# A change to a kernel

A Trainium2 kernel in raw Bass. Each change is traced through the code before it is run; then its result is given, and at the end why.

## The inputs

From the reference program:

~~~python
kernel_name = 'mk_conv_attn_hybrid_d2_conv_nchw512_r2_d289b2'
~~~

The reference program's inputs, by name, type and shape:

~~~text
x: float32 [8, 256, 32, 32]
L0_conv_norm_w: float32 [256]
L0_conv_norm_b: float32 [256]
L0_conv_qkv_w: float32 [768, 256]
L0_conv_qkv_b: float32 [768]
L0_conv_proj_w: float32 [256, 256]
L0_conv_proj_b: float32 [256]
L1_attn_W_K: float32 [256, 256]
L1_attn_b_K: float32 [256]
L1_attn_W_Q: float32 [256, 256]
L1_attn_b_Q: float32 [256]
L1_attn_W_V: float32 [256, 256]
L1_attn_b_V: float32 [256]
L1_attn_W_O: float32 [256, 256]
L1_attn_b_O: float32 [256]
L1_ffn_expert_sel: float32 [32, 256]
L1_ffn_keys: float32 [32, 256, 64]
L1_ffn_values: float32 [32, 64, 256]
~~~

## The kernel

This version passes the check below. Parts that the changes do not touch are left out, as marked.

~~~python
from contextlib import ExitStack
import numpy as np
import concourse.bass as bass
from concourse import mybir
ACT = mybir.ActivationFunctionType
ALU = mybir.AluOpType
AX_X = mybir.AxisListType.X
F32 = mybir.dt.float32
F32R = mybir.dt.float32r
BF16 = mybir.dt.bfloat16
P = 128
HALF = 512
HEADS_PER_GROUP = 4
MASKED = -1.0e30
def spread(main, side):
    out, done = [], 0
    for n, step in enumerate(main):
        out.append(step)
        upto = len(side) * (n + 1) // len(main)
        out += side[done:upto]
        done = upto
    return out
class Steps:
    def __init__(self, tiles, halves, channel_tiles, expert_tiles):
        self.tiles, self.halves, self.groups, self.experts = tiles, halves, channel_tiles, expert_tiles
    def qk(self, st, g, halves=None):
        out = []
        for hf in range(self.halves) if halves is None else halves:
            out += [("qk", st, g, "q", hf), ("qk", st, g, "k", hf), ("stack", st, g, hf)]
# ... lines 30 to 70 stand in the diff
LINKS = {"gn": 11, "norm": 1, "lna": 1, "lnb": 5, "logits": 5}
N_CONSTS = 15
def events(steps):
    kinds = {}
    def add(kind, key):
        kinds.setdefault(kind, {})[key] = len(kinds.get(kind, {})) + 1
    turn = {"one": 0, "two": 0}
# ... lines 78 to 80 left out
    for s in steps:
        kind = s[0]
        add(kind, s)
        if kind in ("gn", "qk", "v", "out", "lna", "lnb", "logits", "turn", "up"):
# ... lines 85 to 88 left out
        if kind in ("top", "row"):
            use("two", s)
        if kind in ("norm", "down"):
# ... lines 92 to 107 stand in the diff
    PH = HALF // P
    G = HEADS_PER_GROUP
    HD = P // G
    MID = 3 * HD
    ET = E * H // P
    EPT = P // H
# ... lines 114 to 120 stand in the diff
    EVENTS = {name: events(steps) for name, steps in SECTIONS.items()}
    class Section:
        def __init__(self, name, it=None):
# ... lines 124 to 127 left out
        def value(self, kind, n):
            before = {"first": [], "head": ["first"], "body": ["first", "head"], "last": ["first", "head"]}
            n += sum(self.total(b, kind) for b in before[self.name])
            if self.name == "body":
                return (self.it - 1) * self.total("body", kind) + n
            if self.name == "last":
                return (B - 1) * self.total("body", kind) + n
            return n
        def wait(self, eng, semaphore, kind, n, each=1):
            value = self.value(kind, n)
            if isinstance(value, int) and value <= 0:
                return
            if self.name == "body" and n + self.total("first", kind) + self.total("head", kind) <= 0:
                assert kind == "up"
                return
            eng.wait_ge(semaphore, value * each)
        def bank(self, u):
            return next((b, self.no[b][u]) for b in ("one0", "one1", "two0", "two1") if u in self.no.get(b, {}))
    def cols(st, i):
        return P * (i + 1) if st else T
    def first(st, hf, k):
# ... lines 149 to 154 stand in the diff
        def sb(name, shape, dt=F32):
            return ctx.enter_context(nc.sbuf_tensor(name, shape, dt))
        def sem(name):
            return ctx.enter_context(nc.semaphore(name))
        w_hi = sb("w_hi", [P, 8, CT, C], F32R)
        w_lo = sb("w_lo", [P, 8, CT, C], F32R)
        bias = sb("bias", [P, 8, CT])
# ... lines 162 to 167 left out
        mask_kq = sb("mask_kq", [P, P], BF16)
        mean_w = sb("mean_w", [P, P])
        block_w = sb("block_w", [P, P])
# ... lines 171 to 196 stand in the diff
        rtmp = squares[:, 0, :]
        w_tok = squares[:, 0, 0:TT * E].rearrange("p (i e) -> p i e", e=E)
        rest = squares[:, 1, 0:TT * (E + 8)].rearrange("p (i e) -> p i e", e=E + 8)
        gated = probs[:, 0, :, :]
        gate_bc = probs[:, 1, :, :]
        ps_two = ctx.enter_context(nc.psum_tensor("ps_two", [P, 2, T], F32))
# ... lines 203 to 208 stand in the diff
        weights_hi = sem("weights_hi")
        weights_lo = sem("weights_lo")
        x_loaded = sem("x_loaded")
        bank_full = {b: sem(f"{b}_full") for b in ("one0", "one1", "two0", "two1")}
        bank_read = {b: sem(f"{b}_read") for b in ("one0", "one1", "two0", "two1")}
        squared_read = sem("squared_read")
        offsets = sem("offsets")
        linked = sem("linked")
# ... lines 217 to 233 stand in the diff
        sel_exp = sem("sel_exp")
        gates = sem("gates")
        gates_out = sem("gates_out")
# ... lines 237 to 243 stand in the diff
            emit(Section("first"), None)
            emit(Section("head"), 0)
            with eng.Fori(1, B) as it:
                emit(Section("body", it), it)
            emit(Section("last"), B)
        block = ctx.enter_context(nc.Block())
        @block.sync
        def _(sp):
            sp.dma_start(x_in[:, :, :], x[0].rearrange("(k p) t -> p k t", p=P)).then_inc(x_loaded, 16)
            sp.dma_start(probs[:, :, :, :].rearrange("p a g t -> p (a g t)"),
                         mats.rearrange("p m k c -> p (m k c)")).then_inc(weights_in, 16)
            sp.dma_start(bias[:, :, :], vecs).then_inc(weights_in, 16)
            sp.dma_start(gnw[:, :, :], norm_wb).then_inc(weights_in, 16)
            sp.dma_start(sel_w[:, :, :], sel_t).then_inc(weights_in, 16)
            def emit(sec, it):
                def hold(semaphore, kind, n, each=1):
                    sec.wait(sp, semaphore, kind, n, each)
                    sp.sem_inc(passed, 1)
# ... lines 262 to 332 stand in the diff
            pool.memset(ident_bf[:], 0.0).then_inc(consts, 1)
            pool.memset(minus_bf[:], 0.0).then_inc(consts, 1)
# ... lines 335 to 337 left out
            pool.memset(mean_w[:], 1.0 / C).then_inc(consts, 1)
# ... lines 339 to 350 left out
                               channel_multiplier=1).then_inc(consts, 1)
            pool.wait_ge(consts, 14)
# ... lines 353 to 358 stand in the diff
                (lh, ll), (rh, rl) = lhs, rhs
                pe.matmul(acc, lh, rh, start=start, stop=False)
                pe.matmul(acc, lh, rl, start=False, stop=False)
                return pe.matmul(acc, ll, rh, start=False, stop=stop)
            def parts(m, k, lo, hi):
                return w_hi[:, m, k, lo:hi], w_lo[:, m, k, lo:hi]
            def acts(k, lo, hi):
                return act_hi[:, k, lo:hi], act_lo[:, k, lo:hi]
            def emit(sec, it):
                def bank(u):
                    b, n = sec.bank(u)
                    sec.wait(pe, bank_read[b], b, n - 1)
                    return (ps_one if b[:3] == "one" else ps_two)[:, int(b[3]), :]
                def filled(mm, u):
                    mm.then_inc(bank_full[sec.bank(u)[0]], 1)
# ... lines 374 to 379 stand in the diff
                    n = 2 if wide else G
# ... lines 381 to 390 stand in the diff
                                  probs[:, sec.no["mix"][s] % 2, j, a:HALF],
                                  start=(k == 0), stop=(k == last_tile(st, hf)))
                def sums(s):
                    _, st, g, hf, k, _ = s
                    a = first(st, hf, k)
                    for j in range(G):
                        mm = pe.matmul(ps_acc[HD * j:HD * j + HD, 1, a:HALF], ones32[:],
                                       probs[:, sec.no["mix"][s] % 2, j, a:HALF],
                                       start=(k == 0), stop=(k == last_tile(st, hf)))
                    mm.then_inc(mixed, 1)
                def times_down(hf, j):
                    m = hf * ET + j
                    read(("up", hf, j))
                    if j == 0:
                        sec.wait(pe, acc_read, "acc", sec.no["acc"][("down", hf)] - 1)
# ... lines 406 to 408 left out
                    mm.then_inc(downed, 1)
                for s in sec.steps:
                    kind = s[0]
                    if kind == "gn":
                        sec.wait(pe, gn_stats, "gn", sec.no["gn"][s])
                        filled(pe.matmul(bank(s)[:, 0:2 * CT], block_w[:],
                                         small[:, 0, :, :].rearrange("p k s -> p (k s)"),
# ... lines 416 to 423 stand in the diff
                        for k in range(CT):
                            mm = split(acc, parts(m, k, P * g, P * g + P),
                                       acts(k, HALF * hf, HALF * hf + HALF), k == 0, k == CT - 1)
                        filled(mm, s)
                    elif kind == "v":
                        _, st, n = s
                        acc = bank(s)
                        for i in range(2):
                            at = (2 * n + i) * P
                            for k in range(CT):
                                mm = split(acc[:, C * i:C * i + C], acts(k, at, at + P),
                                           parts(4 * st + 2, k, 0, C), k == 0, k == CT - 1)
# ... lines 436 to 444 stand in the diff
                            c1 = min(c0 + HALF, n_keys)
                            diag = st == 1 and c1 == n_keys
                            mm = pe.matmul(acc[:, c0:c1], q_st[0:MID, g, j, P * i:P * i + P],
                                           k_st[0:MID, g, j, c0:c1], start=True, stop=not diag)
                            if diag:
# ... lines 450 to 467 stand in the diff
                        for n in range(G // per):
                            if n == G // per // 2 and k > 0:
# ... lines 470 to 472 left out
                            for j in range(per * n, per * n + per):
                                at = acc[:, HALF * (j % per):HALF * (j % per) + HALF]
# ... lines 475 to 479 left out
                            filled(mm, u)
                        if k > 0:
# ... lines 482 to 493 stand in the diff
                                       acts(k, HALF * hf, HALF * hf + HALF), k == 0, k == CT - 1)
                        filled(mm, s)
                    elif kind == "lna":
                        _, ln, hf = s
# ... lines 498 to 503 left out
                    elif kind == "lnb":
                        sec.wait(pe, squared, "lnb", sec.no["lnb"][s])
# ... lines 506 to 517 left out
                    elif kind == "turn":
                        sec.wait(pe, gates, "logits", 0)
# ... lines 520 to 524 left out
                        filled(mm, s)
                    elif kind == "up":
# ... lines 527 to 533 stand in the diff
                                           start=(k == 0), stop=(k == CT - 1))
                        filled(mm, s)
# ... lines 536 to 545 left out
        def _(act):
# ... lines 547 to 551 left out
            def emit(sec, it):
# ... lines 553 to 556 left out
                def read(u):
                    b, n = sec.bank(u)
                    sec.wait(act, bank_read[b], b, n)
                def done(ins, u):
                    ins.then_inc(bank_read[sec.bank(u)[0]], 1)
# ... lines 562 to 566 left out
                for s in sec.steps:
                    kind = s[0]
                    if kind == "gn":
                        gn_seen += 1
                        sec.wait(act, gn_var, "gn", gn_seen)
# ... lines 572 to 604 stand in the diff
                        _, st, g, hf, k, wide = s
                        a = first(st, hf, k)
                        n = sec.no["mix"][s]
                        sec.wait(act, mixed, "mix", n - 2)
                        if n <= 2 and sec.name == "body":
                            sec.wait(act, acc_read, "acc", sec.no["acc"][("down", NH - 1)])
                        per = 2 if wide else 1
                        for i in range(G // per):
                            acc = full(s + (i,)).rearrange("p (g t) -> p g t", g=per)
                            done(act.activation(probs[:, n % 2, per * i:per * i + per, a:HALF], acc[:, :, a:HALF],
# ... lines 615 to 621 stand in the diff
                        _, ln, hf = s
                        read(s)
                        n = lnb_seen
                        sec.wait(act, squared_read, "lnb", n)
                        act.activation(squares[:, :, :], xn[:, :, half(hf)], ACT.Square).then_inc(squared, 1)
                    elif kind == "lnb":
                        _, ln, hf = s
                        lnb_seen += 1
                        read(s)
                        sec.wait(act, xn_ready, "lnb", lnb_seen - 1)
                        inverse_root(rstd[:], var_sb[:],
                                     sec.value("gn", gn_seen) + sec.value("lnb", lnb_seen), ln_root)
                        if ln == 0:
                            sec.wait(act, xn_ready, "lnb", lnb_seen)
                            act.copy(act_hi[:, :, half(hf)], xn[:, :, half(hf)]).then_inc(acts_hi, 1)
# ... lines 637 to 641 left out
        def _(dve):
# ... lines 643 to 653 left out
            def emit(sec, it):
# ... lines 655 to 658 left out
                def read(u):
                    b, n = sec.bank(u)
                    sec.wait(dve, bank_read[b], b, n)
                def done(ins, u):
                    ins.then_inc(bank_read[sec.bank(u)[0]], 1)
                links = [0]
                def link(ins):
                    links[0] += 1
                    ins.then_inc(linked, 1)
                    sec.wait(dve, linked, "link", links[0])
# ... lines 669 to 673 left out
                for s in sec.steps:
                    kind = s[0]
                    if kind == "gn":
# ... lines 677 to 683 left out
                        for k in range(CT):
                            ins = dve.bn_aggr(mv[:, k, :], st6[:, k, :, :].rearrange("p h s -> p (h s)"))
# ... lines 686 to 696 left out
                        dve.tensor_scalar(small[:, 4, :, 0], small[:, 3, :, 1], 1e-5, None,
                                          ALU.add).then_inc(gn_var, 1)
                        sec.wait(dve, gn_root, "gn", n)
                        refine(small[:, 5, :, 0], small[:, 4, :, 0], small[:, 5, :, 1])
                        link(dve.tensor_tensor(small[:, 6, :, 0], small[:, 5, :, 0], gnw[:, 0, :], ALU.mult))
                        dve.tensor_tensor(small[:, 6, :, 1], small[:, 2, :, 0], small[:, 6, :, 0],
                                          ALU.mult).then_inc(linked, 1)
                        links[0] += 1
                        sec.wait(dve, linked, "link", links[0])
# ... lines 706 to 743 stand in the diff
                                                 op0=ALU.add, op1=ALU.subtract).then_inc(att_lo, 1)
                    elif kind == "out":
                        _, st, hf, ct = s
# ... lines 747 to 753 stand in the diff
                    elif kind == "lna":
                        _, ln, hf = s
# ... lines 756 to 760 left out
                    elif kind == "lnb":
                        _, ln, hf = s
# ... lines 763 to 766 left out
                        sec.wait(dve, ln_root, "lnb", n)
# ... lines 768 to 776 left out
                    elif kind == "logits":
# ... lines 778 to 781 left out
                        for i in range(TT):
                            ins = dve.max(top8[:, i, :], pad_sel[:, i, 0:E])
                        link(ins)
                        link(dve.memset(top8[:, :, 2:8], -1.0))
                        dve.sem_inc(passed, 1)
                        for i in range(TT):
                            ins = dve.match_replace(rest[:, i, :], top8[:, i, :], pad_sel[:, i, :], 0.0)
# ... lines 789 to 793 left out
                    elif kind == "up":
                        _, hf, j = s
# ... lines 796 to 802 stand in the diff
                    elif kind == "down":
                        hf = s[1]
                        sec.wait(dve, downed, "up", (hf + 1) * ET)
                        dve.tensor_tensor(x_res[:, 0, half(hf)], ps_acc[:, 0, :], x_res[:, 0, half(hf)], ALU.add)
                        dve.tensor_tensor(x_res[:, 1, half(hf)], ps_acc[:, 1, :], x_res[:, 1, half(hf)],
                                          ALU.add).then_inc(acc_read, 1)
# ... lines 809 to 812 left out
def kernel(**inputs):
# ... lines 814 to 816 left out
    B, C, Hh, Ww = a["x"].shape
    T = Hh * Ww
    CT = C // P
# ... lines 820 to 823 left out
    mats = [qkv[:, n].reshape(C, C).T for n in range(3)] + [a["L0_conv_proj_w"].T]
    mats += [a["L1_attn_W_" + n] for n in "QKVO"]
    vecs = [qkv_b[:, n].reshape(C) for n in range(3)] + [a["L0_conv_proj_b"]]
    vecs += [a["L1_attn_b_" + n] for n in "QKVO"]
    keys = a["L1_ffn_keys"]
    E, _, H = keys.shape
    ET = E * H // P
    def by_partition(m):
        return np.moveaxis(m.reshape(m.shape[:-1] + (CT, P)), -1, 0)
    arrays = {
        "x_in_dram": a["x"].reshape(B, C, T),
        "mats_dram": np.stack(mats).reshape(8, CT, P, C).transpose(2, 0, 1, 3),
# ... lines 836 to 843 stand in the diff
    args = [nc.dram_tensor(n, v.shape, mybir.dt.from_np(v.dtype), kind="ExternalInput").ap()
            for n, v in arrays.items()]
    out = nc.dram_tensor("out_dram", (B, C, T), F32, kind="ExternalOutput").ap()
    w_dram = nc.dram_tensor("gates_dram", (E, T), F32, kind="Internal").ap()
# ... lines 848 to 850 left out
~~~

## The check

Each version is built for the chip and then run in the instruction-level simulator with its race detector on. The run must end, and the outputs must be finite and agree with the reference within bounds. A version can fail by a data race, a semaphore race, a deadlock, NaN or inf, wrong values, a read of memory that it has not written, or a refusal by the build. The simulator fills memory that was never written with NaN and refuses most reads of bytes that still belong to an earlier tile.

## Change 1, to the kernel above

~~~diff
--- before.py
+++ after.py
@@ -30,41 +30,50 @@
         return out
     def v(self, st):
         return [("v", st, n) for n in range(self.tiles // 2)]
-    def top(self, st, g):
+    def top(self, st, g, hf):
+        per_half = self.tiles // self.halves
         out = []
         for j in range(HEADS_PER_GROUP):
-            out += [("top", st, g, j, i) for i in range(self.tiles)] + [("row", st, g, j)]
+            out += [("top", st, g, j, i) for i in range(per_half * hf, per_half * (hf + 1))] + [("row", st, g, j, hf)]
         return out
-    def mix(self, st, g, hf, wide):
+    def mix(self, st, g, hf, wide, late=()):
         last = self.tiles // self.halves * (hf + 1) if st else self.tiles
-        return [("mix", st, g, hf, k, wide) for k in range(last)] + [("norm", st, g, hf)]
+        steps = [("mix", st, g, hf, k, wide) for k in range(last)]
+        return steps[:2] + list(late) + steps[2:] + [("norm", st, g, hf)]
     def out(self, st, hf):
         return [("out", st, hf, ct) for ct in range(self.groups)]
     def first(self):
-        return [("gn",), ("split",)] + self.qk(0, 0)
+        return [("gn",), ("split", 0), ("split", 1)] + self.qk(0, 0) + self.v(0)[:2]
     def experts_of(self, tops):
         ups = [("up", hf, j) for hf in range(self.halves) for j in range(self.experts)]
-        cut = self.experts
         steps = spread(ups, tops) if tops else ups
-        at = steps.index(("up", 0, cut - 1)) + 1
+        at = steps.index(("up", 0, self.experts - 1)) + 1
         return steps[:at] + [("down", 0)] + steps[at:] + [("down", 1)]
     def batch(self, experts):
-        tops = self.top(0, 0) + self.top(0, 1)
+        tops = self.top(0, 0, 0) + self.top(0, 0, 1) + self.top(0, 1, 0) + self.top(0, 1, 1)
+        steps = self.v(0)[2:] + self.qk(0, 1)
         if experts:
-            steps = [("turn",)] + self.v(0) + self.qk(0, 1) + tops[:4] + self.experts_of(tops[4:])
+            steps += tops[:10] + [("turn",)] + tops[10:14] + self.experts_of(tops[14:])
         else:
-            steps = self.v(0) + spread(self.top(0, 0), self.qk(0, 1)) + self.top(0, 1)
-        steps += self.mix(0, 0, 0, True) + self.mix(0, 0, 1, True) + self.mix(0, 1, 0, True)
-        steps += spread(self.mix(0, 1, 1, True)[:-1],
-                        self.out(0, 0) + [("lna", 0, 0), ("lnb", 0, 0)] + self.qk(1, 0, [0]))
-        steps += [("norm", 0, 1, 1)] + self.out(0, 1) + [("lna", 0, 1), ("lnb", 0, 1)] + self.qk(1, 0, [1])
-        steps += self.v(1)[:2] + spread(self.top(1, 0), self.v(1)[2:] + self.qk(1, 1))
-        steps += spread(self.mix(1, 0, 0, False) + self.mix(1, 0, 1, False), self.top(1, 1))
-        steps += spread(self.mix(1, 1, 0, True), [("gn",)])
-        steps += spread(self.mix(1, 1, 1, True)[:-1], self.out(1, 0) + [("lna", 1, 0), ("lnb", 1, 0)])
-        steps += [("norm", 1, 1, 1)] + self.out(1, 1)
-        ahead = self.qk(0, 0)
-        steps += [("split",), ("lna", 1, 1)] + ahead[:3] + [("lnb", 1, 1)] + ahead[3:] + [("logits",)]
+            steps += tops
+        steps += self.mix(0, 0, 0, True)
+        steps += self.mix(0, 0, 1, True, [("fin", 0, 0, 0)])
+        steps += self.mix(0, 1, 0, True, [("fin", 0, 0, 1)])
+        main = self.mix(0, 1, 1, True, [("fin", 0, 1, 0)] + self.out(0, 0))[:-1]
+        side = [("lna", 0, 0), ("lnb", 0, 0)] + self.qk(1, 0, [0]) + self.top(1, 0, 0)
+        side = side[:15] + self.v(1)[:2] + side[15:]
+        steps += main[:5] + spread(main[5:], side) + [("norm", 0, 1, 1)]
+        steps += self.qk(1, 1, [0]) + [("fin", 0, 1, 1)] + self.out(0, 1) + [("lna", 0, 1)]
+        main = self.mix(1, 0, 0, False)
+        steps += spread(main[:2], self.top(1, 1, 0)) + [("lnb", 0, 1)] + main[2:]
+        steps += self.qk(1, 0, [1]) + [("fin", 1, 0, 0)] + self.v(1)[2:] + self.qk(1, 1, [1])
+        steps += spread(self.mix(1, 1, 0, False), self.top(1, 0, 1))
+        steps += spread(self.mix(1, 0, 1, False, [("fin", 1, 1, 0)]), self.top(1, 1, 1))
+        main = self.mix(1, 1, 1, True, [("fin", 1, 0, 1), ("gn",)] + self.out(1, 0))[:-1]
+        side = [("lna", 1, 0), ("lnb", 1, 0), ("split", 0)] + self.qk(0, 0, [0])
+        steps += main[:5] + spread(main[5:], side) + [("norm", 1, 1, 1), ("fin", 1, 1, 1)] + self.out(1, 1)
+        v, ahead = self.v(0)[:2], self.qk(0, 0, [1])
+        steps += [("lna", 1, 1), v[0], ("split", 1), ("lnb", 1, 1), v[1]] + ahead + [("logits",)]
         return steps
     def last(self):
         return [("turn",)] + self.experts_of([])
@@ -92,16 +101,15 @@
             add("acc", s)
         if kind == "split" or kind == "lnb" and s[1] == 0:
             add("acts", s)
-        if kind == "stack" and s[3] == 0:
-            add(f"stacks{s[2]}", s[:3])
-            add("stacks", s[:3])
+        if kind == "stack":
+            add(f"stacks{s[2]}{s[3]}", s[:3])
         for n in range(LINKS.get(kind, 0)):
             add("link", s + (n,))
     return kinds
-def kernel_body(nc: bass.Bass, x, mats, vecs, norm_wb, sel_t, keys_t, values, out, w_dram):
+def kernel_body(nc: bass.Bass, x, mats, vecs, norm_wb, sel_t, experts, out, w_dram):
     B, C, T = x.shape
     E = sel_t.shape[2]
-    H = values.shape[0] // E
+    H = experts.shape[0] * P // E
     CT = C // P
     NH = T // HALF
     TT = T // P
@@ -114,7 +122,7 @@
     RING = 4
     SCALE = float(HD) ** -0.5
     NORM_GROUP = C // 32
-    STACK = 16 * 6 * NH
+    STACK = 16 * 3
     assert NH == 2 and ET * NH % RING == 0
     plan = Steps(TT, NH, CT, ET)
     SECTIONS = {"first": plan.first(), "head": plan.batch(False), "body": plan.batch(True), "last": plan.last()}
@@ -149,6 +157,9 @@
         return max(0, P * (k - PH * hf)) if st else 0
     def last_tile(st, hf):
         return (PH * (hf + 1) if st else TT) - 1
+    def last_mix(sec, s):
+        _, st, g, hf = s
+        return next(m for m in sec.no["mix"] if m[1:5] == (st, g, hf, last_tile(st, hf)))
     def half(hf):
         return slice(HALF * hf, HALF * hf + HALF)
     with ExitStack() as ctx:
@@ -171,26 +182,27 @@
         ones32 = sb("ones32", [P, HD])
         x_in = sb("x_in", [P, CT, T])
         x_res = sb("x_res", [P, CT, T])
-        xg = sb("xg", [P, CT, T])
+        xt = sb("xt", [P, CT, HALF])
         xn = sb("xn", [P, CT, T])
         act_hi = sb("act_hi", [P, CT, T], F32R)
         act_lo = sb("act_lo", [P, CT, T], F32R)
-        nat_hi = sb("nat_hi", [P, 2, T], F32R)
-        nat_lo = sb("nat_lo", [P, 2, T], F32R)
-        q_st = sb("q_st", [P, CT, G, T], F32R)
-        k_st = sb("k_st", [P, CT, G, T], F32R)
+        nat = sb("nat", [P, 4, T], F32R)
+        stacks = sb("stacks", [P, 2, CT, G, T], F32R)
+        q_st, k_st = stacks[:, 0, :, :, :], stacks[:, 1, :, :, :]
         v_sb = sb("v_sb", [P, TT, C])
         probs = sb("probs", [P, 2, G, HALF])
         squares = sb("squares", [P, CT, HALF])
         tops = sb("tops", [P, G, TT], BF16)
         rsum = sb("rsum", [P, HALF])
+        o_sb = sb("o_sb", [P, HALF])
         var_sb = sb("var_sb", [P, HALF])
         rstd = sb("rstd", [P, HALF])
         st6 = sb("st6", [P, CT, NH, 6])
         mv = sb("mv", [P, CT, 2])
         small = sb("small", [P, 8, CT, 2])
-        keys_sb = sb("keys_sb", [P, RING, CT, P])
-        vals_sb = sb("vals_sb", [P, RING, C])
+        expert_sb = sb("expert_sb", [P, RING, CT * P + C])
+        keys_sb = expert_sb[:, :, 0:CT * P].rearrange("p r (k c) -> p r k c", k=CT)
+        vals_sb = expert_sb[:, :, CT * P:CT * P + C]
         pad_sel = sb("pad_sel", [P, TT, E + 8])
         top8 = sb("top8", [P, TT, 8])
         w_turn = sb("w_turn", [P, NH, P])
@@ -203,6 +215,7 @@
         ps_one = ctx.enter_context(nc.psum_tensor("ps_one", [P, 2, HALF], F32))
         ps_acc = ctx.enter_context(nc.psum_tensor("ps_acc", [P, 2, HALF], F32))
         passed = sem("passed")
+        passed_too = sem("passed_too")
         consts = sem("consts")
         fills = sem("fills")
         weights_in = sem("weights_in")
@@ -217,17 +230,20 @@
         gn_stats = sem("gn_stats")
         gn_var = sem("gn_var")
         gn_root = sem("gn_root")
-        xg_ready = sem("xg_ready")
+        xt_ready = sem("xt_ready")
         logged = sem("logged")
         ln_root = sem("ln_root")
         xn_ready = sem("xn_ready")
         acts_hi = sem("acts_hi")
         acts_lo = sem("acts_lo")
         nat_hi_ready = sem("nat_hi_ready")
-        stacked = [[sem(f"stacked{g}_{j}") for j in range(G)] for g in range(CT)]
+        stacked = [[[sem(f"stacked{g}_{hf}_{j}") for j in range(G)] for hf in range(NH)] for g in range(CT)]
+        v_ready = sem("v_ready")
         row_ready = sem("row_ready")
         mixed = sem("mixed")
         acc_read = sem("acc_read")
+        out_read = sem("out_read")
+        att_ready = sem("att_ready")
         att_hi = sem("att_hi")
         att_lo = sem("att_lo")
         squared = sem("squared")
@@ -237,7 +253,7 @@
         gate_in = [sem(f"gate_in{n}") for n in range(RING)]
         expert_in = [sem(f"expert_in{n}") for n in range(RING)]
         downed = sem("downed")
-        stored = sem("stored")
+        stored = [sem(f"stored{hf}") for hf in range(NH)]
         def f(ap):
             return ap.bitcast(F32)
         def run(eng, emit):
@@ -262,71 +278,43 @@
                 def read(u):
                     b, n = sec.bank(u)
                     hold(bank_read[b], b, n)
-                def load_expert(m):
-                    j = m % ET
-                    sp.dma_start(keys_sb[:, m % RING, :, :], keys_t[:, j, :, :]).then_inc(expert_in[m % RING], 16)
-                    sp.dma_start(vals_sb[:, m % RING, :], values[P * j:P * j + P, :]).then_inc(expert_in[m % RING], 16)
-                def load_gates(m):
-                    hf, j = divmod(m, ET)
-                    for e in range(EPT):
-                        row = w_dram[EPT * j + e:EPT * j + e + 1, HALF * hf:HALF * hf + HALF]
-                        sp.dma_start(gate_bc[H * e:H * e + H, m % RING, :],
-                                     bass.AP(row.tensor, row.offset, [[0, H], [1, HALF]])
-                                     ).then_inc(gate_in[m % RING], 16)
                 for s in sec.steps:
                     if s[0] == "stack":
                         _, st, g, hf = s
                         read(("qk", st, g, "q", hf))
                         read(("qk", st, g, "k", hf))
-                        if hf == 0:
-                            norms = sec.no.get("acc", {})
-                            if ("norm", st, g, NH - 1) in norms and (st or sec.name == "head"):
-                                back = 4 if st else 99
-                                n = norms[("norm", st, g, NH - 1)] - back
-                            elif sec.name == "body" and g:
-                                n = 0
-                            else:
-                                n = norms.get(("norm", 1, g, NH - 1), 0)
-                            hold(acc_read, "acc", n)
+                        if st:
+                            hold(acc_read, "acc", sec.no["acc"][("norm", 0, g, NH - 1)])
+                        elif g == 0 and sec.name != "first":
+                            hold(acc_read, "acc", sec.no["acc"][("norm", 1, g, NH - 1)])
+                        elif sec.name == "body":
+                            hold(acc_read, "acc", 0)
                         for j in range(G):
                             rows = slice(HD * j, HD * j + HD)
-                            for stack, n, parts in ((q_st, 0, (nat_hi, nat_hi, nat_lo)),
-                                                    (k_st, 1, (nat_hi, nat_lo, nat_hi))):
-                                for quad, part in enumerate(parts):
-                                    sp.dma_start(f(stack[HD * quad:HD * quad + HD, g, j, half(hf)]),
-                                                 f(part[rows, n, half(hf)])).then_inc(stacked[g][j], 16)
+                            for quad, pair in enumerate((slice(0, 4, 2), slice(0, 4, 3), slice(1, 3, 1))):
+                                sp.dma_start(f(stacks[HD * quad:HD * quad + HD, :, g, j, half(hf)]),
+                                             f(nat[rows, pair, half(hf)])).then_inc(stacked[g][hf][j], 16)
                     if s == ("out", 0, NH - 1, CT - 1):
                         read(s)
                         sp.dma_start(x_in[:, :, :],
                                      x[bass.ds(next_batch(it, B), 1)].rearrange("a (k p) t -> p (a k) t", p=P)
                                      ).then_inc(x_loaded, 16)
                     if s[0] == "turn":
-                        for m in range(RING):
-                            load_expert(m)
                         read(s)
                         for i in range(TT):
                             sp.dma_start(w_dram[:, P * i:P * i + P],
                                          w_turn[E * (i % PH):E * (i % PH) + E, i // PH, :]).then_inc(gates_out, 16)
-                        hold(gates_out, "turn", sec.no["turn"][s], 16 * TT)
-                        hold(acc_read, "acc", 0)
-                        for m in range(RING):
-                            load_gates(m)
-                    if s[0] == "up":
-                        m = s[1] * ET + s[2]
-                        if 1 <= m and m - 1 + RING < NH * ET:
-                            hold(downed, "up", m)
-                            load_expert(m - 1 + RING)
-                            load_gates(m - 1 + RING)
                     if s[0] == "down":
                         hf = s[1]
                         hold(acc_read, "acc", sec.no["acc"][s])
                         where = out[B - 1:B] if sec.name == "last" else out[bass.ds(it - 1, 1)]
                         sp.dma_start(where.rearrange("a (k p) t -> p (a k) t", p=P)[:, :, half(hf)],
-                                     x_res[:, :, half(hf)]).then_inc(stored, 16)
+                                     x_res[:, :, half(hf)]).then_inc(stored[hf], 16)
             run(sp, emit)
             last = Section("last")
             last.wait(sp, gates_out, "turn", 1, 16 * TT)
-            last.wait(sp, stored, "down", NH, 16)
+            for hf in range(NH):
+                last.wait(sp, stored[hf], "turn", 1, 16)
         @block.gpsimd
         def _(pool):
             pool.memset(ident[:], 0.0).then_inc(consts, 1)
@@ -353,6 +341,33 @@
             pool.affine_select(out=blocks, in_=blocks, compare_op=ALU.is_ge, fill=0.0, base=NORM_GROUP - 1,
                                pattern=[[NORM_GROUP, P // NORM_GROUP], [0, NORM_GROUP]],
                                channel_multiplier=-1).then_inc(consts, 1)
+            def emit(sec, it):
+                def hold(semaphore, kind, n, each=1):
+                    sec.wait(pool, semaphore, kind, n, each)
+                    pool.sem_inc(passed_too, 1)
+                def load_expert(m):
+                    pool.dma_start(expert_sb[:, m % RING, :], experts[m % ET]).then_inc(expert_in[m % RING], 16)
+                def load_gates(m):
+                    hf, j = divmod(m, ET)
+                    row = w_dram[EPT * j:EPT * j + EPT, half(hf)]
+                    pool.dma_start(gate_bc[:, m % RING, :],
+                                   bass.AP(row.tensor, row.offset, [[T, EPT], [0, H], [1, HALF]])
+                                   ).then_inc(gate_in[m % RING], 16)
+                for s in sec.steps:
+                    if s[0] == "turn":
+                        hold(acc_read, "acc", 0)
+                        for m in range(RING):
+                            load_expert(m)
+                        hold(gates_out, "turn", sec.no["turn"][s], 16 * TT)
+                        for m in range(RING):
+                            load_gates(m)
+                    if s[0] == "up":
+                        m = s[1] * ET + s[2]
+                        if 1 <= m and m - 1 + RING < NH * ET:
+                            hold(downed, "up", m)
+                            load_expert(m - 1 + RING)
+                            load_gates(m - 1 + RING)
+            run(pool, emit)
         @block.tensor
         def _(pe):
             def split(acc, lhs, rhs, start, stop):
@@ -374,6 +389,12 @@
                 def read(u):
                     b, n = sec.bank(u)
                     sec.wait(pe, bank_read[b], b, n)
+                def maxima(s):
+                    _, st, g, j, hf = s
+                    u = ("top", st, g, j, PH * hf + PH - 1)
+                    others = [("top", st, g, j, i) for i in range(PH * hf, PH * hf + PH - 1)]
+                    others = [o for o in others if sec.bank(o)[0] != sec.bank(u)[0]]
+                    return others[-1:] + [u]
                 def times_values(s):
                     _, st, g, hf, k, wide = s
                     a = first(st, hf, k)
@@ -381,10 +402,10 @@
                     read(s + (n - 2,))
                     read(s + (n - 1,))
                     if k == 0:
-                        if g == 0 and hf == 0 and wide:
-                            read(("v", st, TT // 2 - 2))
-                            read(("v", st, TT // 2 - 1))
+                        if g == 0:
+                            sec.wait(pe, v_ready, "v", sec.no["v"][("v", st, (last_tile(st, hf) - 1) // 2)])
                         sec.wait(pe, acc_read, "acc", sec.no["acc"][("norm", st, g, hf)] - 1)
+                        sec.wait(pe, out_read, "norm", sec.no["norm"][("norm", st, g, hf)] - 1)
                     for j in range(G):
                         c = P * g + HD * j
                         pe.matmul(ps_acc[HD * j:HD * j + HD, 0, a:HALF], v_sb[:, k, c:c + HD],
@@ -416,8 +437,8 @@
                                          start=True, stop=True), s)
                     elif kind == "qk":
                         _, st, g, w, hf = s
-                        key = ("lnb", 0, hf) if st else ("split",)
-                        if key in sec.no["acts"] and not (st == 0 and g == 1):
+                        key = ("lnb", 0, hf) if st else ("split", hf)
+                        if g == 0:
                             sec.wait(pe, acts_lo, "acts", sec.no["acts"][key])
                         acc = bank(s)
                         m = 4 * st + "qk".index(w)
@@ -436,9 +457,10 @@
                         filled(mm, s)
                     elif kind == "top":
                         _, st, g, j, i = s
-                        if i == 0:
-                            n = sec.no.get(f"stacks{g}", {}).get(("stack", st, g), 0) if (st or g) else 0
-                            sec.wait(pe, stacked[g][j], f"stacks{g}", n, STACK)
+                        if i % PH == 0:
+                            for hf in [i // PH] if st else range(NH) if i == 0 else []:
+                                n = sec.no[f"stacks{g}{hf}"][("stack", st, g)] if st or g else 0
+                                sec.wait(pe, stacked[g][hf][j], f"stacks{g}{hf}", n, STACK)
                         acc = bank(s)
                         n_keys = cols(st, i)
                         for c0 in range(0, n_keys, HALF):
@@ -450,18 +472,18 @@
                                 mm = pe.matmul(acc[:, c1 - P:c1], ident_bf[:], mask_qk[:], start=False, stop=True)
                         filled(mm, s)
                     elif kind == "row":
-                        _, st, g, j = s
-                        read(("top", st, g, j, TT - 2))
-                        read(("top", st, g, j, TT - 1))
-                        acc = bank(s)
-                        for i in range(TT):
+                        _, st, g, j, hf = s
+                        for u in maxima(s):
+                            read(u)
+                        acc = bank(s)
+                        for i in range(PH * hf, PH * hf + PH):
                             mm = pe.matmul(acc[MID:MID + 1, P * i:P * i + P], tops[:, j, i:i + 1], minus_bf[:],
                                            start=True, stop=True)
                         filled(mm, s)
                     elif kind == "mix":
                         _, st, g, hf, k, wide = s
-                        if hf == 0 and k == 0:
-                            sec.wait(pe, row_ready, "row", sec.no["row"][("row", st, g, G - 1)])
+                        if k == 0:
+                            sec.wait(pe, row_ready, "row", sec.no["row"][("row", st, g, G - 1, hf)])
                         a = first(st, hf, k)
                         diag = st == 1 and k >= PH * hf
                         per = 2 if wide else 1
@@ -482,12 +504,11 @@
                             sums(("mix", st, g, hf, k - 1, wide))
                     elif kind == "norm":
                         _, st, g, hf = s
-                        key = next(m for m in sec.no["mix"] if m[1:5] == (st, g, hf, last_tile(st, hf)))
-                        times_values(key)
-                        sums(key)
+                        times_values(last_mix(sec, s))
+                        sums(last_mix(sec, s))
                     elif kind == "out":
                         _, st, hf, ct = s
-                        sec.wait(pe, att_lo, "norm", sec.no["norm"][("norm", st, CT - 1, hf)])
+                        sec.wait(pe, att_lo, "fin", sec.no["fin"][("fin", st, CT - 1, hf)])
                         acc = bank(s)
                         for k in range(CT):
                             mm = split(acc, parts(4 * st + 3, k, P * ct, P * ct + P),
@@ -527,7 +548,7 @@
                         _, hf, j = s
                         m = hf * ET + j
                         r = m % RING
-                        pe.wait_ge(expert_in[r], (sec.value("turn", 0) * (NH * ET // RING) + m // RING + 1) * 32)
+                        pe.wait_ge(expert_in[r], (sec.value("turn", 0) * (NH * ET // RING) + m // RING + 1) * 16)
                         acc = bank(s)
                         for k in range(CT):
                             mm = pe.matmul(acc, keys_sb[:, r, k, :], xn[:, k, half(hf)],
@@ -572,33 +593,34 @@
                         inverse_root(small[:, 5, :, 0], small[:, 4, :, 0],
                                      sec.value("gn", gn_seen) + sec.value("lnb", lnb_seen), gn_root)
                     elif kind == "split":
-                        sec.wait(act, xg_ready, "gn", sec.no["gn"][("gn",)])
+                        hf = s[1]
+                        sec.wait(act, xt_ready, "split", sec.no["split"][s])
                         if sec.name != "first":
-                            read(("out", 1, NH - 1, CT - 1))
-                        act.copy(act_hi[:, :, :], xg[:, :, :]).then_inc(acts_hi, 1)
+                            read(("out", 1, hf, CT - 1))
+                        act.copy(act_hi[:, :, half(hf)], xt[:, :, :]).then_inc(acts_hi, 1)
                     elif kind == "qk":
                         _, st, g, w, hf = s
                         acc = full(s)
                         if w == "q":
                             other = 1 - g
-                            n = sec.no[f"stacks{g}"][("stack", st, g)]
-                            before = {(0, 0): ("stacks1", 2), (0, 1): ("stacks0", 0),
-                                      (1, 0): ("stacks1", 1), (1, 1): ("stacks0", 1)}[(st, g)]
-                            if sec.name == "first":
-                                before = ("stacks1", 0)
+                            n = {(0, 0): 2, (0, 1): 0, (1, 0): 1, (1, 1): 1}[(st, g)] if sec.name != "first" else 0
                             for j in range(G):
-                                sec.wait(act, stacked[other][j], *before, STACK)
+                                sec.wait(act, stacked[other][hf][j], f"stacks{other}{hf}", n, STACK)
                         m = 4 * st + "qk".index(w)
-                        act.activation(nat_hi[:, "qk".index(w), half(hf)], acc, ACT.Identity,
+                        act.activation(nat[:, 2 * "qk".index(w), half(hf)], acc, ACT.Identity,
                                        bias=bias[:, m, g:g + 1]).then_inc(nat_hi_ready, 1)
                     elif kind == "v":
                         _, st, n = s
                         done(act.copy(v_sb[:, 2 * n:2 * n + 2, :].rearrange("p i c -> p (i c)"), full(s)), s)
+                        b, number = sec.bank(s)
+                        sec.wait(act, bank_read[b], b, number)
+                        act.sem_inc(v_ready, 1)
                     elif kind == "row":
-                        _, st, g, j = s
+                        _, st, g, j, hf = s
                         b, n = sec.bank(s)
                         full(s)
-                        done(act.copy(q_st[MID:MID + 1, g, j, :], ps_two[MID:MID + 1, int(b[3]), :]), s)
+                        done(act.copy(q_st[MID:MID + 1, g, j, half(hf)],
+                                      ps_two[MID:MID + 1, int(b[3]), half(hf)]), s)
                         sec.wait(act, bank_read[b], b, n)
                         act.sem_inc(row_ready, 1)
                     elif kind == "mix":
@@ -615,7 +637,12 @@
                                                 ACT.Exp, scale=SCALE), s + (i,))
                     elif kind == "norm":
                         _, st, g, hf = s
-                        sec.wait(act, acc_read, "acc", sec.no["acc"][s])
+                        sec.wait(act, mixed, "mix", sec.no["mix"][last_mix(sec, s)])
+                        sec.wait(act, att_ready, "norm", sec.no["norm"][s] - 1)
+                        act.copy(o_sb[:], ps_acc[:, 0, :]).then_inc(out_read, 1)
+                    elif kind == "fin":
+                        _, st, g, hf = s
+                        sec.wait(act, att_ready, "norm", sec.no["norm"][("norm",) + s[1:]])
                         act.activation(act_hi[:, g, half(hf)], rsum[:], ACT.Identity,
                                        bias=bias[:, 4 * st + 2, g:g + 1]).then_inc(att_hi, 1)
                     elif kind == "lna":
@@ -706,38 +733,46 @@
                         dve.tensor_tensor(small[:, 7, :, 0], gnw[:, 1, :], small[:, 6, :, 1],
                                           ALU.subtract).then_inc(offsets, 1)
                         sec.wait(dve, offsets, "gn", n)
+                    elif kind == "split":
+                        hf = s[1]
+                        n = sec.no["split"][s]
+                        sec.wait(dve, acts_lo, "acts", sec.no["acts"][s] - 1)
                         for k in range(CT):
-                            ins = dve.tensor_scalar(xg[:, k, :], x_in[:, k, :], small[:, 6, k, 0:1],
+                            ins = dve.tensor_scalar(xt[:, k, :], x_in[:, k, half(hf)], small[:, 6, k, 0:1],
                                                     small[:, 7, k, 0:1], ALU.mult, ALU.add)
-                        ins.then_inc(xg_ready, 1)
-                    elif kind == "split":
+                        ins.then_inc(xt_ready, 1)
+                        sec.wait(dve, xt_ready, "split", n)
                         sec.wait(dve, acts_hi, "acts", sec.no["acts"][s])
-                        sec.wait(dve, xg_ready, "gn", sec.no["gn"][("gn",)])
-                        dve.tensor_tensor(act_lo[:, :, :], xg[:, :, :], f(act_hi[:, :, :]),
+                        dve.tensor_tensor(act_lo[:, :, half(hf)], xt[:, :, :], f(act_hi[:, :, half(hf)]),
                                           ALU.subtract).then_inc(acts_lo, 1)
                     elif kind == "qk":
                         _, st, g, w, hf = s
-                        m, n = 4 * st + "qk".index(w), "qk".index(w)
+                        m, n = 4 * st + "qk".index(w), 2 * "qk".index(w)
                         acc = full(s)
                         sec.wait(dve, nat_hi_ready, "qk", sec.no["qk"][s])
-                        done(dve.scalar_tensor_tensor(out=nat_lo[:, n, half(hf)], in0=acc, scalar=bias[:, m, g:g + 1],
-                                                      in1=f(nat_hi[:, n, half(hf)]), op0=ALU.add,
+                        done(dve.scalar_tensor_tensor(out=nat[:, n + 1, half(hf)], in0=acc, scalar=bias[:, m, g:g + 1],
+                                                      in1=f(nat[:, n, half(hf)]), op0=ALU.add,
                                                       op1=ALU.subtract), s)
                     elif kind == "top":
                         _, st, g, j, i = s
                         acc = full(s)
-                        if i == 0:
-                            sec.wait(dve, row_ready, "row", sec.no["row"][("row", st, g, j)] - G)
+                        if i % PH == 0:
+                            sec.wait(dve, row_ready, "row", sec.no["row"][("row", st, g, j, i // PH)] - G)
                         done(dve.reduce_max(tops[:, j, i:i + 1], acc[:, 0:cols(st, i)], AX_X), s)
                     elif kind == "norm":
                         _, st, g, hf = s
-                        key = next(m for m in sec.no["mix"] if m[1:5] == (st, g, hf, last_tile(st, hf)))
-                        sec.wait(dve, mixed, "mix", sec.no["mix"][key])
-                        sec.wait(dve, att_lo, "norm", sec.no["norm"][s] - 1)
-                        link(dve.reciprocal(rsum[:], ps_acc[:, 1, :]))
-                        dve.tensor_tensor(rsum[:], ps_acc[:, 0, :], rsum[:], ALU.mult).then_inc(acc_read, 1)
+                        sec.wait(dve, mixed, "mix", sec.no["mix"][last_mix(sec, s)])
+                        sec.wait(dve, att_lo, "fin", sec.no["norm"][s] - 1)
+                        dve.tensor_copy(rsum[:], ps_acc[:, 1, :]).then_inc(acc_read, 1)
                         sec.wait(dve, acc_read, "acc", sec.no["acc"][s])
-                        sec.wait(dve, att_hi, "norm", sec.no["norm"][s])
+                        link(dve.reciprocal(rsum[:], rsum[:]))
+                        sec.wait(dve, out_read, "norm", sec.no["norm"][s])
+                        dve.tensor_tensor(rsum[:], o_sb[:], rsum[:], ALU.mult).then_inc(att_ready, 1)
+                    elif kind == "fin":
+                        _, st, g, hf = s
+                        n = sec.no["fin"][s]
+                        sec.wait(dve, att_ready, "norm", n)
+                        sec.wait(dve, att_hi, "fin", n)
                         dve.scalar_tensor_tensor(out=act_lo[:, g, half(hf)], in0=rsum[:],
                                                  scalar=bias[:, 4 * st + 2, g:g + 1],
                                                  in1=f(act_hi[:, g, half(hf)]),
@@ -747,7 +782,7 @@
                         acc = full(s)
                         before = x_res if st else x_in
                         if st == 0 and sec.name == "body":
-                            sec.wait(dve, stored, "down", hf + 1, 16)
+                            sec.wait(dve, stored[hf], "turn", 1, 16)
                         done(dve.scalar_tensor_tensor(out=x_res[:, ct, half(hf)], in0=acc,
                                                       scalar=bias[:, 4 * st + 3, ct:ct + 1],
                                                       in1=before[:, ct, half(hf)], op0=ALU.add, op1=ALU.add), s)
@@ -796,7 +831,7 @@
                         m = hf * ET + j
                         acc = full(s)
                         r = m % RING
-                        dve.wait_ge(gate_in[r], (sec.value("turn", 0) * (NH * ET // RING) + m // RING + 1) * 16 * EPT)
+                        dve.wait_ge(gate_in[r], (sec.value("turn", 0) * (NH * ET // RING) + m // RING + 1) * 16)
                         sec.wait(dve, downed, "up", m + 1 - RING)
                         done(dve.scalar_tensor_tensor(out=gated[:, r, :], in0=acc, scalar=0.0,
                                                       in1=gate_bc[:, r, :], op0=ALU.max, op1=ALU.mult), s)
@@ -836,8 +871,9 @@
         "vecs_dram": by_partition(np.stack(vecs)),
         "norm_dram": by_partition(np.stack([a["L0_conv_norm_w"], a["L0_conv_norm_b"]])),
         "sel_dram": a["L1_ffn_expert_sel"].T.reshape(CT, P, E).transpose(1, 0, 2),
-        "keys_dram": keys.transpose(1, 0, 2).reshape(CT, P, ET, P).transpose(1, 2, 0, 3),
-        "values_dram": a["L1_ffn_values"].reshape(E * H, C),
+        "experts_dram": np.concatenate(
+            [keys.transpose(1, 0, 2).reshape(CT, P, ET, P).transpose(2, 1, 0, 3).reshape(ET, P, C),
+             a["L1_ffn_values"].reshape(ET, P, C)], axis=2),
     }
     arrays = {n: np.ascontiguousarray(v) for n, v in arrays.items()}
     nc = bacc.Bacc("TRN2", target_bir_lowering=False, num_devices=1)
~~~

### Trace

1. Hunks in order.
- `Steps`: `top` and `row` go per half. `mix` takes `late` steps. `split` goes per half. New `fin` step. Parts of `v`, `qk`, `top` and `out` move.
- `events`: counters `stacks{g}{hf}`.
- Arguments: keys and values become `experts`.
- `STACK` 48. `last_mix` is new.
- Buffers: `xt` for `xg`; `nat` [P,4,T]; `stacks` holding q and k; `o_sb`; `expert_sb`.
- Semaphores: `passed_too`, `xt_ready`, `stacked[g][hf][j]`, `v_ready`, `out_read`, `att_ready`, `stored[hf]`.
- SP: paired stack DMAs, new holds, expert and gate loads removed.
- Pool: takes those loads over.
- PE: `maxima`, waits on `v_ready`, `out_read`, `acts`, stacks, rows and `fin`.
- ACT and DVE: `split`, `norm`, `fin`, `row`, `v`.
- Host: `experts_dram`.

2. Stack DMAs. `slice(0,4,2)` gives nat 0,2 (q hi, k hi); `slice(0,4,3)` gives 0,3 (q hi, k lo); `slice(1,3,1)` gives 1,2 (q lo, k hi). The old lists were q: hi,hi,lo and k: hi,lo,hi, so they match. Both sides are [32,2,512]. Three DMAs of 16 make 48 = `STACK`.

3. Is `nat` overwritten too early? Per half, the order is (0,0),(0,1),(1,0),(1,1),(0,0). A batch counts stacks0h as (1,0)=1,(0,0)=2 and stacks1h as (0,1)=1,(1,1)=2. The table gives (0,1): 0, the previous section's last; (1,0): 1; (1,1): 1; (0,0): 2. Each names its predecessor. DVE's low part follows `nat_hi_ready`. This wait also finishes each `stacked` round before the next can increment it.

4. Are `stacks` overwritten while PE reads? (1,g) holds for norm(0,g,1), after every top and mix of (0,g). (0,0) ahead holds for norm(1,0,1), which precedes mix(1,1,1). (0,1) in the body holds for acc 0, all earlier accs including norm(1,1,1). `acc_read` comes from DVE after `mixed` of the last tile, and PE matmuls complete in program order.

5. Are stack reads covered? For st=0, i=0 waits for both halves. For st=1, tile 0 waits for half 0 and tile 4 for half 1; tile 4 needs 640 keys, with half 0 already awaited. Causal mix hf=0 uses tiles 0 to 3 only.

6. `v(1)[:2]` sits inside mix(0,1,1): does it overwrite live tiles 0 to 3? `side` has 2+3+20+2=27 entries, with v at 15 and 16. `main[5:]` is mix 2 to 7, with cuts 4,9,13,18. Both v steps follow mix k=5, which has issued values for k=4. ACT's copy waits for a later PE matmul, so tiles 0 to 3 have been read. `v_ready` numbers: ("v",0,3) is 2 in a batch, plus 2 from `first`. ACT waits for its copy's `bank_read` before `sem_inc`.

7. Activations. v[0] and v[1] at the batch end read half 0, after qk(0,0,[0]) awaited split 0; v(0)[2:] follows qk(0,0,[1]). fin(1,0,0) overwrites half 0 after qk(1,0,[0]), qk(1,1,[0]) and v(1)[:2]; its `att_ready` descends from a later `mixed`. fin(1,0,1) likewise follows every half 1 reader. split hf waits for `read(("out", 1, hf, CT - 1))`.

8. `xt`. split 1 waits `acts_lo` for the preceding act, and that instruction waited for `acts_hi`. So ACT and DVE have both read `xt`. In `first` the first value is 0 and skipped, the second is 1. `small` rows 6 and 7 are held until the next gn, a section later.

9. norm and fin. Norm order: (0,0,0),(0,0,1),(0,1,0),(0,1,1),(1,0,0),(1,1,0),(1,0,1),(1,1,1). The fins appear in that same order, each before the next norm. The wait `att_lo` at norm-1 is therefore satisfiable. `rsum` is rewritten only after the previous fin, and no lnb or gn step lies between a norm and its fin. `o_sb` waits for `att_ready` n-1. ACT reads `ps_acc` bank 0 and DVE bank 1, different PSUM banks; the Trainium skill says different banks do not collide.

10. `acc_read` no longer covers bank 0; does `times_down` race with ACT's copy of norm(1,1,1)? Its printed wait is only `acc_read`. But PE awaited `att_lo` of fin(1,1,1) at out(1,1), which follows `att_ready`, which follows `out_read`. Ordered. Mix k=0 awaits `out_read` itself.

11. Rows. DVE waits for row number minus 4, the same j in the preceding block; blocks never interleave, so older reads of `tops` are covered. Row copies take one half of bank and target. mix hf waits for row (G-1, hf), always placed earlier.

12. out. fin(1,1,0) is number 6 and fin(1,0,0) 5, so out(1,0) has both channels; out(0,0) waits for fin 3, which includes fin 1. `main[5:]` of mix(1,1,1) starts with out(1,0,1), and the first cut is 6·1//7=0, so lna(1,0) follows it.

13. Pool loads. acc 0 covers the last norm and down, so `probs` and `expert_sb` are free; refills wait for `downed` m. `gates_out` is awaited for all 16·TT before gates are read. SP's removed wait also protected `w_turn`: Pool's wait leads to `gate_in`, which DVE awaits before the later `gates`, PE turn and its copy. `w_dram` is covered by the same chain. One DMA per slot matches 16 in both waits.

14. The gate source is [EPT,H,512] against a [128,512] target. Element counts and order agree (row e, repeated H times). Whether the builder demands equal shapes is not in the printed lines; the Trainium skill does not say. A source may repeat, it states.

15. `stored[hf]`: one increment per section with turn; the body value is `it`, last is B. Host: (ET,P,CT,P) flattened matches `keys_sb`; values follow at column C. Argument order agrees.

16. Space: −8−16−64−8+4+16+64+8+2 = −2 KiB net. The body's "up"-only assertion meets no new non-positive kind: fin, norm and row all have head totals.

17. Deadlock: every engine walks one step list, and each new wait names an earlier step or an earlier part of the same step (ACT and DVE in norm: ACT first needs only `mixed` and the previous `att_ready`).

18. Forecast: no fault is found. The riskiest new access is v(1)[:2] over live values, closed by the cut after mix 5; the remaining doubt is the gate DMA's shape.

Verdict before the run: it passes the check (chance of passing: 76 in 100).

### Result

The version passed the check.

## Why change 1 passed

A near version failed with a semaphore race:

~~~text
SemaphoreRace: DVE (I-9302) waits for semaphore $166 stored >= 16, which can be met by SP (I-311) (incremented it to 16) and also by SP (I-320) (incremented it to 32): on hardware the wait may pass after either.
~~~

From that version to this one:

~~~diff
--- before.py
+++ after.py
@@ -254,5 +254,5 @@
         expert_in = [sem(f"expert_in{n}") for n in range(RING)]
         downed = sem("downed")
-        stored = sem("stored")
+        stored = [sem(f"stored{hf}") for hf in range(NH)]
         def f(ap):
             return ap.bitcast(F32)
@@ -310,9 +310,10 @@
                         where = out[B - 1:B] if sec.name == "last" else out[bass.ds(it - 1, 1)]
                         sp.dma_start(where.rearrange("a (k p) t -> p (a k) t", p=P)[:, :, half(hf)],
-                                     x_res[:, :, half(hf)]).then_inc(stored, 16)
+                                     x_res[:, :, half(hf)]).then_inc(stored[hf], 16)
             run(sp, emit)
             last = Section("last")
             last.wait(sp, gates_out, "turn", 1, 16 * TT)
-            last.wait(sp, stored, "down", NH, 16)
+            for hf in range(NH):
+                last.wait(sp, stored[hf], "turn", 1, 16)
         @block.gpsimd
         def _(pool):
@@ -782,5 +783,5 @@
                         before = x_res if st else x_in
                         if st == 0 and sec.name == "body":
-                            sec.wait(dve, stored, "down", hf + 1, 16)
+                            sec.wait(dve, stored[hf], "turn", 1, 16)
                         done(dve.scalar_tensor_tensor(out=x_res[:, ct, half(hf)], in0=acc,
                                                       scalar=bias[:, 4 * st + 3, ct:ct + 1],
~~~

The place where this version could most easily have broken is the pair of output stores. `down` 0 and `down` 1 each issue a DMA from `x_res`, and in the body `out` of stage 0 then overwrites `x_res` half by half.

The near version counted both stores on one `stored`. In the body's first pass DVE waited for `hf + 1` times 16, so 16 was meant as "half 0 has left". The message says that this 16 "can be met by SP (I-311) (incremented it to 16) and also by SP (I-320) (incremented it to 32)". Nothing orders the two completions. The Trainium skill's DMA page gives the rule: DMAs in flight that share a semaphore can fill each other's count, so each in-flight slot needs its own.

`stored[hf]` gives each half its own count, with one store per section. `sec.wait(dve, stored[hf], "turn", 1, 16)` asks for 16·`it`, and only that half's stores can supply it. DVE passes this wait before the next section's store.

The earlier kernel also had one `stored`. It passed the check, but the printed lines do not settle what ordered its two increments. Expert and gate loads were issued on its SP queue after store 0, but queue order alone puts their writes only after that store's reads within one ring, not after its increments. The change moves those loads to Pool.

On a chip. No chip run of this version is shown, and a pass in the simulator leaves that open.

The trace in hindsight. The forecast was right. Step 15 decided it: one increment per section with `turn`, body value `it`, last B. It counted correctly but never asked why one shared count would fail, and step 18 named another access as the riskiest.

Step 10 is false in "Its printed wait is only `acc_read`": `times_down` also prints `read(("up", hf, j))`. The closing chain through `att_lo`, `att_ready` and `out_read` stands.

The numbers of steps 2, 3, 6, 12 and 16 recount correctly: slices, 27 entries, cuts 4, 9, 13, 18, and −2 KiB.

Step 13's `w_turn` chain rests partly on left-out `turn` lines, and step 15's argument order on a left-out call. The pass settles step 14's doubt: the build accepts the gate DMA's shapes.

To carry over. When DMA loads move to another queue, check every semaphore that two stores share: a wait for the first store's count needs the second store's increments ordered after the first's or after the wait, or a semaphore for each store.
